# A change to a kernel

A Trainium2 kernel in raw Bass for eight cores. Each change is traced through the code before it is run; then its result is given, and at the end why.

## The inputs

From the reference program:

~~~python
kernel_name = 'mk_macaron_d1_jaxref_1024_4acb8f'
def setup_inputs(seed: int = 0):
    np.random.seed(seed)
    _w = jnp.asarray
    def _L0_attn_setup():
        import jax, jax.numpy as jnp
        import numpy as np
        N_HEADS = 16
        key = jax.random.key(seed)
        k1, k2 = jax.random.split(key)
        B, N, D = (2, 2048, 1024)
        hidden_states = jax.random.normal(k1, (B, N, D), dtype=jnp.float32)
        std = 0.02 / np.sqrt(2.0 * 24 * D)
        queries_weight = jax.random.normal(k2, (D, D), dtype=jnp.float32) * std
        return {'hidden_states': hidden_states, 'queries_weight': queries_weight}
    _L0_attn_in = _L0_attn_setup()
    def _L0_ffn_setup():
        import jax, jax.numpy as jnp
        import numpy as np
        B, N, D = (4, 2048, 1024)
        SPARSITY = 0.01
        key = jax.random.key(seed)
        k1, k2, k3 = jax.random.split(key, 3)
        x = jax.random.normal(k1, (B, N, D), dtype=jnp.float32)
        spatial = jax.random.normal(k2, (D, D), dtype=jnp.float32) * 0.02
        freq = jnp.fft.fft(spatial, axis=-1)
        k = int(D * SPARSITY)
        mag = jnp.abs(freq)
        kth = jax.lax.top_k(mag, k)[0][:, -1:]
        w_sparse = jnp.where(mag >= kth, freq, 0.0 + 0j)
        bias = jax.random.normal(k3, (D,), dtype=jnp.float32) * 0.01
        return {'x': x, 'w_freq_real': jnp.real(w_sparse).astype(jnp.float32), 'w_freq_imag': jnp.imag(w_sparse).astype(jnp.float32), 'bias': bias}
    _L0_ffn_in = _L0_ffn_setup()
    _d = {
        "L0_attn_hidden_states": _L0_attn_in["hidden_states"],
        "L0_attn_queries_weight": _L0_attn_in["queries_weight"],
        "L0_ffn_w_freq_real": _L0_ffn_in["w_freq_real"],
        "L0_ffn_w_freq_imag": _L0_ffn_in["w_freq_imag"],
        "L0_ffn_bias": _L0_ffn_in["bias"],
    }
    _x0 = _d["L0_attn_hidden_states"]
    _d["L0_attn_hidden_states"] = jax.random.normal(jax.random.fold_in(jax.random.key(seed), 1), (8, 4096, 1024), dtype=_x0.dtype)
    del _x0
    return _d
~~~

## The kernel

This version passes the check below. Parts that the changes do not touch are left out, as marked.

~~~python
import contextlib
import numpy as np
import concourse.bass as bass
import concourse.mybir as mybir
from concourse.bass_utils import run_bass_kernel_spmd
F32 = mybir.dt.float32
F16 = mybir.dt.float16
F32R = mybir.dt.float32r
BF16 = mybir.dt.bfloat16
AF = mybir.ActivationFunctionType
ALU = mybir.AluOpType
AX = mybir.AxisListType
D = 1024
T = 4096
NG = T // 128
NP = NG // 2
NH = 16
EPS = 1e-5
SPL = 128.0
SPH = 80.0
WS = 256.0
QK = 1.0 / 512.0
VS = 8.0
VA = (1.0 - 1.0 / (VS * VS)) ** 0.5
TINY = 1e-36
TS = 4096.0
NSLOT = 6
RING = [(1, 0), (1, 1)]
# ... lines 29 to 32 left out
RPOS = {item: i + 2 for i, item in enumerate(RING)}
BANKS = [0, 1, 4, 5, 2, 3, 6, 7]
GSLOT = {(0, 0): 0, (1, 0): 512, (1, 1): 1024, (0, 1): 1536}
def build_program():
    nc = bass.Bass("TRN2", target_bir_lowering=False)
    d_x = nc.dram_tensor("x", [T, D], F32, kind="ExternalInput")
    d_wq = nc.dram_tensor("wq", [D, D], F32, kind="ExternalInput")
    d_wra = nc.dram_tensor("wra", [512, D], F32, kind="ExternalInput")
    d_wrb = nc.dram_tensor("wrb", [512, D], F32, kind="ExternalInput")
    d_wia = nc.dram_tensor("wia", [512, D], F32, kind="ExternalInput")
    d_wib = nc.dram_tensor("wib", [512, D], F32, kind="ExternalInput")
    d_row0 = nc.dram_tensor("row0", [1, 2 * D], F32, kind="ExternalInput")
    d_bias = nc.dram_tensor("bias", [D], F32, kind="ExternalInput")
    d_tab = nc.dram_tensor("tab", [D, 1024], F16, kind="ExternalInput")
    d_mask = nc.dram_tensor("mask128", [128, 128], F32, kind="ExternalInput")
    d_id = nc.dram_tensor("ident", [128, 128], F32, kind="ExternalInput")
    d_out = nc.dram_tensor("out", [T, D], F32, kind="ExternalOutput")
    with contextlib.ExitStack() as S0:
        E0 = S0.enter_context
        with contextlib.ExitStack() as S2:
            ps_all = S2.enter_context(nc.psum_tensor("ps_all", [128, 4096], F32))
        ps_T = E0(nc.psum_tensor("ps_T", [128, 1024], F32))
        ps_A = [E0(nc.psum_tensor("ps_A0", [128, 1024], F32)),
                E0(nc.psum_tensor("ps_A1", [128, 1024], F32))]
        ps_S = E0(nc.psum_tensor("ps_S", [128, 512], F32))
        ps_B = E0(nc.psum_tensor("ps_B", [128, 512], F32))
        def sem(name):
            return E0(nc.semaphore(name))
# ... lines 61 to 89 left out
        m_qx = sem("m_qx")
# ... lines 91 to 98 left out
        m_mv = {k: sem("m_mv%d" % k) for k in (1, 2, 3)}
        m_ve = {k: sem("m_ve%d" % k) for k in (1, 2, 3)}
        m_rs = {k: sem("m_rs%d" % k) for k in (1, 2, 3)}
        m_n = {k: sem("m_n%d" % k) for k in (1, 2, 3)}
        m_b = {k: sem("m_b%d" % k) for k in (1, 3)}
        m_t = {k: sem("m_t%d" % k) for k in (1, 2, 3)}
        m_pu = {k: sem("m_pu%d" % k) for k in (1, 2, 3)}
# ... lines 106 to 125 left out
        s_ones = E0(nc.sbuf_tensor("s_ones", [128, 128], F32))
        smask = E0(nc.sbuf_tensor("smask", [128, 128], F32))
        sid = E0(nc.sbuf_tensor("sid", [128, 128], F32))
        gq = E0(nc.sbuf_tensor("gq", [128, 16], F32))
        sexp = E0(nc.sbuf_tensor("sexp", [128, 2], F32))
        snv = E0(nc.sbuf_tensor("snv", [128, 2], F32))
        scal = E0(nc.sbuf_tensor("scal", [128, 12], F32))
        bnst = {k: [E0(nc.sbuf_tensor("bnst%d%d" % (k, j), [128, 12], F32)) for j in range(2)]
                for k in (1, 2, 3)}
        mv = {k: [E0(nc.sbuf_tensor("mv%d%d" % (k, j), [128, 4], F32)) for j in range(2)]
              for k in (1, 2, 3)}
        rstd = {k: [E0(nc.sbuf_tensor("rstd%d%d" % (k, j), [128, 2], F32)) for j in range(2)]
                for k in (1, 2, 3)}
        with contextlib.ExitStack() as S1:
            E1 = S1.enter_context
            tst = E1(nc.sbuf_tensor("tst", [128, 8192], F16))
            fold = E1(nc.sbuf_tensor("fold", [128, 2048], F32))
            gf = E1(nc.sbuf_tensor("gf", [128, 2048], F32))
            tU = E1(nc.sbuf_tensor("tU", [128, 4096], F32R))
            tV = E1(nc.sbuf_tensor("tV", [128, 4096], F32R))
            gX = E1(nc.sbuf_tensor("gX", [128, 8192], F32R))
            gY = E1(nc.sbuf_tensor("gY", [128, 8192], F32R))
            with contextlib.ExitStack() as S4:
                row0 = S4.enter_context(nc.sbuf_tensor("row0_sb", [1, 2048], F32))
            uX = [E1(nc.sbuf_tensor("uX0", [128, 4096], F32R))]
            uY = [E1(nc.sbuf_tensor("uY0", [128, 4096], F32R))]
            with contextlib.ExitStack() as S4:
                E4 = S4.enter_context
                wst = [E4(nc.sbuf_tensor("wst0", [128, 4096], F32)),
                       E4(nc.sbuf_tensor("wst1", [128, 4096], F32))]
            uX.append(E1(nc.sbuf_tensor("uX1", [128, 4096], F32R)))
            uY.append(E1(nc.sbuf_tensor("uY1", [128, 4096], F32R)))
            junk = E1(nc.sbuf_tensor("junk", [128, 2048], F32))
        nA = [E0(nc.sbuf_tensor("nA%d" % j, [128, 1024], F32)) for j in range(2)]
        R = [E0(nc.sbuf_tensor("R%d" % j, [128, 1024], F32)) for j in range(2)]
        with contextlib.ExitStack() as S1:
            wqA = S1.enter_context(nc.sbuf_tensor("wqA", [128, 4096], F32))
        R += [E0(nc.sbuf_tensor("R%d" % j, [128, 1024], F32)) for j in range(2, NSLOT)]
        with contextlib.ExitStack() as S1:
            wqB = S1.enter_context(nc.sbuf_tensor("wqB", [128, 4096], F32))
        qU = E0(nc.sbuf_tensor("qU", [128, 2048], F16))
        qV = E0(nc.sbuf_tensor("qV", [128, 2048], F16))
        E0(nc.sbuf_tensor("pad5", [128, 1024], F32))
        qX = E0(nc.sbuf_tensor("qX", [128, 2048], F16))
        qY = E0(nc.sbuf_tensor("qY", [128, 2048], F16))
        sX = [E0(nc.sbuf_tensor("sX%d" % j, [128, 2048], F16)) for j in range(2)]
        sY = [E0(nc.sbuf_tensor("sY0", [128, 2048], F16))]
        with contextlib.ExitStack() as S1:
            vc = S1.enter_context(nc.sbuf_tensor("vc", [128, 1024], F32))
        sY.append(E0(nc.sbuf_tensor("sY1", [128, 2048], F16)))
        wMX = E0(nc.sbuf_tensor("wMX", [128, 8192], F16))
        with contextlib.ExitStack() as S1:
            vt = S1.enter_context(nc.sbuf_tensor("vt", [128, 2048], F32))
        vU = [E0(nc.sbuf_tensor("vU%d" % j, [128, 1024], F16)) for j in range(2)]
        vV = [E0(nc.sbuf_tensor("vV%d" % j, [128, 1024], F16)) for j in range(2)]
        sU = [E0(nc.sbuf_tensor("sU0", [128, 1024], F16))]
        sV = [E0(nc.sbuf_tensor("sV0", [128, 1024], F16))]
        wMY = E0(nc.sbuf_tensor("wMY", [128, 8192], F16))
        with contextlib.ExitStack() as S1:
            mst = [S1.enter_context(nc.sbuf_tensor("mst%d" % j, [128, 2048], F32))
                   for j in range(2)]
        sM = [E0(nc.sbuf_tensor("sM%d" % j, [128, 1024], F32)) for j in range(2)]
        n2 = [E0(nc.sbuf_tensor("n2%d" % j, [128, 1024], F32)) for j in range(2)]
        wQX = E0(nc.sbuf_tensor("wQX", [128, 8192], F16))
        sU.append(E0(nc.sbuf_tensor("sU1", [128, 1024], F16)))
        sV.append(E0(nc.sbuf_tensor("sV1", [128, 1024], F16)))
        E0(nc.sbuf_tensor("pad2", [128, 3072], F32))
        wQY = E0(nc.sbuf_tensor("wQY", [128, 8192], F16))
        pU = [E0(nc.sbuf_tensor("pU%d" % j, [128, 1024], F16)) for j in range(2)]
        E0(nc.sbuf_tensor("pad3", [128, 1024], F32))
        pV = [E0(nc.sbuf_tensor("pV%d" % j, [128, 1024], F16)) for j in range(2)]
        E0(nc.sbuf_tensor("pad4", [128, 1024], F32))
        pU.append(E0(nc.sbuf_tensor("pU2", [128, 1024], F16)))
        pV.append(E0(nc.sbuf_tensor("pV2", [128, 1024], F16)))
        sqj = E0(nc.sbuf_tensor("sqj", [128, 1024], F32))
        sbias = E0(nc.sbuf_tensor("sbias", [128, 1024], F32))
        block = E0(nc.Block())
        def tile128(buf, ob, j):
            return buf[:, 1024 * ob + 128 * j:1024 * ob + 128 * (j + 1)]
        def qbank(P, half):
            return 1 - half if P == NP - 1 else half
        def bank(i):
            return ps_all[:, 512 * i:512 * (i + 1)]
        def wqsrc(j):
            return (wqB if j < 4 else wqA)[:, 1024 * (j % 4):1024 * (j % 4 + 1)]
        def sc_(m, i):
            return scal[:, 6 * m + i:6 * m + i + 1]
        def sy_load(sy, g):
            sy.dma_start(R[g % NSLOT][:, :], d_x[128 * g:128 * (g + 1), :]
                         ).then_inc(m_dx[g % NSLOT], 16)
        @block.sync
        def _(sy):
            for t in range(4):
                if t >= 2:
                    sy.wait_ge(m_fold, 2 * (t - 1))
                for n, src_ in enumerate((d_wra, d_wrb, d_wia, d_wib)):
                    sy.dma_start(wst[t % 2][:, 1024 * n:1024 * (n + 1)],
                                 src_[128 * t:128 * (t + 1), :]
                                 ).then_inc((m_dwr if n < 2 else m_dwi)[t % 2], 16)
                if t == 0:
                    sy.dma_start(row0[:, :], d_row0.ap()).then_inc(m_drow, 16)
                sy.dma_start(tst[:, 2048 * t:2048 * (t + 1)].rearrange("p (n a) -> p n a", a=1024),
                             d_tab[256 * t:256 * (t + 1), :].rearrange("(n p) a -> p n a", p=128)
                             ).then_inc(m_dtab[t], 16)
            sy.dma_start(smask[:, :], d_mask.ap()).then_inc(m_dsm, 16)
            sy.dma_start(sid[:, :], d_id.ap()).then_inc(m_dsm, 16)
            sy.dma_start(sbias[:, :], d_bias.ap().unsqueeze(0).broadcast_to([128, D])
                         ).then_inc(m_dbias, 16)
            sy.wait_ge(m_tu, 4)
            sy.wait_ge(m_tv, 4)
            for g in range(2):
                sy_load(sy, g)
            sy.wait_ge(m_gx, 8)
            sy.wait_ge(m_gy, 8)
            sy.wait_ge(m_gq, 4)
            for h in range(2):
                for j in range(4):
                    if h:
                        sy.wait_ge(m_qq, j + 1)
                    r0 = 512 * h + 128 * j
                    sy.dma_start(wqA[:, 1024 * j:1024 * (j + 1)], d_wq[r0:r0 + 128, :]
                                 ).then_inc(m_dq[h], 16)
            sy.wait_ge(m_v, 4)
            for j in range(4):
                sy.dma_start(wqB[:, 1024 * j:1024 * (j + 1)], d_wq[128 * j:128 * (j + 1), :]
                             ).then_inc(m_dq[2], 16)
            sy.wait_ge(m_qx, 4)
            sy.wait_ge(m_qy, 4)
            for g in range(2, NSLOT):
                sy_load(sy, g)
            for g in range(NG - 1):
                sy.wait_ge(m_e[3], g + 1)
                sy.dma_start(d_out[128 * g:128 * (g + 1), :], R[g % NSLOT][:, :]
                             ).then_inc(m_do[g % NSLOT], 16)
                if g + NSLOT < NG:
                    sy.wait_ge(m_do[g % NSLOT], 16 * (g // NSLOT + 1))
                    sy_load(sy, g + NSLOT)
            for h in range(2):
                sy.wait_ge(m_eh, h + 1)
                sy.dma_start(d_out[128 * (NG - 1):T, 512 * h:512 * (h + 1)],
                             R[(NG - 1) % NSLOT][:, 512 * h:512 * (h + 1)]
                             ).then_inc(m_doh, 16)
            for s in range(NSLOT):
                sy.wait_ge(m_do[s], 16 * len(range(s, NG - 1, NSLOT)))
            sy.wait_ge(m_doh, 32)
            sy.wait_ge(m_dsm, 32)
            sy.wait_ge(m_dbias, 16)
        def gp_scales(gp, m, undo):
# ... lines 274 to 280 left out
            gp.tensor_scalar(sc_(m, 2), sc_(m, 0), WS * (SPH - 1.0), None,
                             op0=ALU.mult).then_inc(m_sc[m], 1)
            gp.tensor_scalar(sc_(m, 3), sc_(m, 0), WS * SPH, None,
                             op0=ALU.mult).then_inc(m_sc[m], 1)
            gp.tensor_scalar(sc_(m, 4), sc_(m, 1), undo / WS, None,
                             op0=ALU.mult).then_inc(m_sc[m], 1)
        def gp_rstd(gp, k, g):
            gp.wait_ge(m_mv[k], g + 1)
            if g >= 2:
                gp.wait_ge(m_n[k], g - 1)
            r2 = rstd[k][g % 2]
            if k == 1:
                gp.tensor_scalar(r2[:, 0:1], mv[k][g % 2][:, 1:2], EPS, None,
                                 op0=ALU.add).then_inc(m_ve[k], 1)
            else:
                vs2 = VS * VS if k == 2 else 1.0
                gp.tensor_scalar(r2[:, 0:1], mv[k][g % 2][:, 3:4], 1.0 / D / vs2, EPS / vs2,
                                 op0=ALU.mult, op1=ALU.add).then_inc(m_ve[k], 1)
            gp.wait_ge(m_ve[k], g + 1)
            gp.tensor_tensor(r2[:, 1:2], r2[:, 0:1], sexp[:, 0:1], op=ALU.pow).then_inc(m_rs[k], 1)
        def gp_bias(gp, k, g):
            r = R[g % NSLOT]
            gp.wait_ge(m_n[k], g + 1)
            gp.tensor_tensor(r[:, :], r[:, :], sbias[:, :], op=ALU.add).then_inc(m_b[k], 1)
        @block.gpsimd
        def _(gp):
            gp.memset(s_ones[:, :], 1.0).then_inc(m_ones, 1)
            gp.memset(sexp[:, 0:1], -0.5).then_inc(m_exp, 1)
            gp.memset(sexp[:, 1:2], 0.5).then_inc(m_exp, 1)
            gp.wait_ge(m_exp, 2)
            gp_rstd(gp, 1, 0)
            gp_rstd(gp, 1, 1)
            gp_scales(gp, 0, 0.5)
            gp.wait_ge(m_bh, 1)
            gp.wait_ge(m_my, 2)
            gp_bias(gp, 1, 0)
            gp.wait_ge(m_my, 4)
            gp_bias(gp, 1, 1)
            gp_scales(gp, 1, 1.0 / QK)
            gp.wait_ge(m_v, 4)
            for j in range(2):
                gp.memset(sU[j][:, :], 0.0).then_inc(m_sz, 1)
                gp.memset(sV[j][:, :], 0.0).then_inc(m_sz, 1)
            gp_rstd(gp, 2, 0)
            for P in range(NP):
                a, b, a1, b1, a2, b2 = [2 * P - 2 + i for i in range(6)]
                gp_rstd(gp, 2, b1)
                if P < NP - 1:
                    gp_rstd(gp, 1, a2)
                if P:
                    gp.wait_ge(m_n[2], b1 + 1)
                    gp_bias(gp, 3, b)
                if P < NP - 1:
                    gp_rstd(gp, 1, b2)
                    gp.wait_ge(m_n[1], b2 + 1)
                    gp_bias(gp, 1, a2)
                    gp_bias(gp, 1, b2)
                gp_rstd(gp, 3, a1)
                if P < NP - 1:
                    gp_rstd(gp, 2, a2)
                    gp.wait_ge(m_n[2], a2 + 1)
                gp_bias(gp, 3, a1)
                gp_rstd(gp, 3, b1)
            gp_bias(gp, 3, NG - 1)
        def pe_transpose(pe, k, g, src):
            pe.wait_ge(m_n[k], g + 1)
            for i in range(8):
                last = pe.matmul(ps_T[:, 128 * i:128 * (i + 1)], src[:, 128 * i:128 * (i + 1)],
                                 sid[:, :], is_transpose=True,
                                 start=(i % 4 == 0), stop=(i % 4 == 3))
            last.then_inc(m_t[k], 1)
        def pe_t_read(pe, k, g):
            pe.wait_ge(m_pu[k], g + 1)
            pe.wait_ge(m_pv[k], g + 1)
        def pe_ffn(pe, k, g, a, parts):
            i = RPOS[k, g] % 3
            for part in parts:
                if part == 0:
                    pe.wait_ge(m_pu[k], g + 1)
                if part == 4:
                    pe.wait_ge(m_pv[k], g + 1)
                plane, w = ((pU[i], wMX), (pV[i], wMY))[part // 4]
                for kb in range(2 * (part % 4), 2 * (part % 4) + 2):
                    for h in range(2):
                        last = pe.matmul(ps_A[a][:, 512 * h:512 * (h + 1)],
                                         plane[:, 128 * kb:128 * (kb + 1)],
                                         w[:, 1024 * kb + 512 * h:1024 * kb + 512 * (h + 1)],
                                         start=(part == 0 and kb == 0),
                                         stop=(part == 7 and kb == 7))
                if part == 7:
                    last.then_inc(m_f[k], 1)
        def pe_ffn_halves(pe, g, a):
            i = RPOS[3, g] % 3
            pe.wait_ge(m_pu[3], g + 1)
            for h in range(2):
                for n, (plane, w) in enumerate(((pU[i], wMX), (pV[i], wMY))):
                    if n == 1 and h == 0:
                        pe.wait_ge(m_pv[3], g + 1)
                    for kb in range(8):
                        last = pe.matmul(ps_A[a][:, 512 * h:512 * (h + 1)],
                                         plane[:, 128 * kb:128 * (kb + 1)],
                                         w[:, 1024 * kb + 512 * h:1024 * kb + 512 * (h + 1)],
                                         start=(n == 0 and kb == 0), stop=(n == 1 and kb == 7))
                last.then_inc(m_fh, 1)
        def pe_first(pe, g, blocks, opens, closes):
            i = RPOS[1, g] % 3
            if opens:
                pe.wait_ge(m_pu[1], g + 1)
            for n, (plane, w) in enumerate(((pU[i], wMX), (pV[i], wMY))):
                if opens and n:
# ... lines 391 to 400 left out
        def pe_query(pe, P, blocks):
            for ob in blocks:
                slot = ps_A[qbank(P, ob // 4)][:, 256 * (ob % 4):256 * (ob % 4 + 1)]
                for kb in range(8):
                    pe.matmul(slot, tile128(wQX, kb, ob), qU[:, 256 * kb:256 * (kb + 1)],
                              start=(kb == 0), stop=False)
                if P == 0 and ob == 0:
                    pe.wait_ge(m_pv[2], 2)
                    pe.wait_ge(m_qy, 8)
                for kb in range(8):
                    last = pe.matmul(slot, tile128(wQY, kb, ob), qV[:, 256 * kb:256 * (kb + 1)],
                                     start=False, stop=(kb == 7))
                if ob % 2:
                    last.then_inc(m_q, 1)
        def pe_score(pe, g, w):
            P, j = g // 2, g % 2
            dst = ps_T
            pe.wait_ge(m_px, 4 * P + 2 * w + 2)
            pe.wait_ge(m_py, 4 * P + 2 * w + 2)
            for p in range(4 * w, 4 * w + 4):
                t0 = 256 * p + 128 * j
                for n, (kk, qq) in enumerate(((qU, qX), (qV, qY))):
                    for half in range(2):
                        c0 = 512 * half + 128 * (p % 4)
                        rows = slice(64 * half, 64 * half + 64)
                        last = pe.matmul(dst[:, c0:c0 + 128], kk[rows, t0:t0 + 128],
                                         qq[rows, t0:t0 + 128],
                                         start=(p % 4 == 0 and n == 0), stop=(p % 4 == 3 and n == 1),
                                         tile_position=(64 * half, 0), skip_group_check=True)
            last.then_inc(m_s, 1)
# ... lines 431 to 474 left out
        def _(pe):
# ... lines 476 to 496 left out
            for at in range(4):
# ... lines 498 to 507 left out
                for i, (n, x, y) in enumerate(order):
                    if at == 2 and i == 2:
                        pe_t_read(pe, 1, 0)
                    if at == 3 and i == 3:
                        pe.wait_ge(m_vt, 6)
                        pe.wait_ge(m_qq, 8)
                        pe.matmul(ps_A[0][:, 0:8], s_ones[:, :], gq[:, 8:16], start=True,
                                  stop=True).then_inc(m_nm, 1)
                    if at == 0 and i < 2:
                        pe.wait_ge(m_ux, 8 + BANKS.index(n) + 1)
                        pe.wait_ge(m_uy, 8 + BANKS.index(n) + 1)
                    if at == 0 and i == 2:
# ... lines 520 to 523 left out
                        pe.matmul(ps_all[:, 3584:3588], s_ones[:, :], gq[:, 0:4], start=True,
                                  stop=True).then_inc(m_nm, 1)
                    b = bank(4 * (at % 2) + n)
                    for r in range(4 * y, 4 * y + 4):
# ... lines 528 to 549 left out
            for P in range(NP - 1):
# ... lines 551 to 563 left out
                    pe_ffn(pe, 3, b, 1, range(4))
                if P:
                    pe_t_read(pe, 2, b1)
                    pe_transpose(pe, 1, a2, nA[0])
                    pe_ffn(pe, 3, b, 1, range(4, 8))
                    pe.wait_ge(m_e[3], a + 1)
                else:
                    pe.wait_ge(m_pu[2], 2)
                    pe.wait_ge(m_qx, 8)
                    pe.wait_ge(m_e[1], 1)
                pe_query(pe, P, (0, 1))
                if P:
                    pe_t_read(pe, 1, a2)
                    pe_transpose(pe, 1, b2, nA[1])
                else:
                    pe_transpose(pe, 1, a2, nA[0])
                pe_query(pe, P, (2, 3))
                if P:
                    pe.wait_ge(m_e[3], b + 1)
                else:
                    pe_t_read(pe, 1, a2)
                    pe_transpose(pe, 1, b2, nA[1])
                    pe.wait_ge(m_e[1], b1 + 1)
                pe_query(pe, P, (4,))
                pe_t_read(pe, 1, b2)
                pe_score(pe, a1, 0)
                pe_query(pe, P, (5, 6))
                pe.wait_ge(m_ma, 4 * P + 1)
# ... lines 592 to 616 left out
            P = NP - 1
# ... lines 618 to 657 left out
            pe_ffn(pe, 3, a1, 0, range(4, 8))
            pe.wait_ge(m_e[3], NG - 2)
            pe_ffn_halves(pe, b1, 1)
        def sc_round(se, k, g):
            se.wait_ge(m_t[k], g + 1)
            if k == 2:
                t3 = ps_T[:, :].rearrange("p (f q) -> p f q", q=128)
                u3 = qU[:, :].rearrange("p (f q) -> p f q", q=256)
                q0 = 128 * (g % 2)
                if g >= 2:
                    se.wait_ge(m_q, 4 * (g // 2))
                    se.wait_ge(m_s, 4 * (g // 2))
                else:
                    se.wait_ge(m_qy, 6)
                se.activation(u3[:, :, q0:q0 + 128], t3, AF.Copy,
                              scale=1.0 / SPH).then_inc(m_pu[2], 1)
                if g >= 2:
                    se.wait_ge(m_o, 2 * (g - 1))
                se.activation(vU[g % 2][:, :], n2[g % 2][:, :], AF.Copy,
                              scale=VA / VS).then_inc(m_vu, 1)
                return
            i = RPOS[k, g]
            if i >= 5:
                kk, gg = RING[i - 5]
                se.wait_ge(m_f[kk], gg + 1)
            se.activation(pU[i % 3][:, :], ps_T[:, :], AF.Copy,
                          scale=1.0 / SPH).then_inc(m_pu[k], 1)
        def sc_query(se, P, b):
            se.wait_ge(m_q, 4 * P + b + 1)
            if P:
                se.wait_ge(m_o, 4 * P)
            se.activation(qX[:, 512 * b:512 * (b + 1)],
                          ps_A[qbank(P, b // 2)][:, 512 * (b % 2):512 * (b % 2 + 1)], AF.Copy,
                          scale=QK / VS * (SPH - 1.0)).then_inc(m_px, 1)
        def sc_score(se, g, w):
            n = 4 * (g // 2) + 2 * w + g % 2
            se.wait_ge(m_ma, n + 1)
            if g >= 2:
                se.wait_ge(m_o, 2 * (g - 1))
            se.activation(sX[g % 2][:, 1024 * w:1024 * (w + 1)], sM[n % 2][:, :], AF.Copy,
                          scale=VA / VS).then_inc(m_ax, 1)
        def sc_state(se, g):
            se.wait_ge(m_st, g + 1)
            if g:
                se.wait_ge(m_o, 2 * g)
            else:
                se.wait_ge(m_sz, 4)
            s4 = sU[(g + 1) % 2][:, :].rearrange("p (f h c) -> p f h c", h=2, c=64)
            for half in range(2):
                rows = slice(64 * half, 64 * half + 64)
                se.activation(s4[rows, :, half, :],
                              ps_S[rows, :].rearrange("p (f c) -> p f c", c=64),
                              AF.Copy, scale=1.0 / SPH).then_inc(m_su, 1)
        def sc_var(se, k, g):
            m = mv[k][g % 2]
            if g >= 2:
                se.wait_ge(m_n[k], g - 1)
            if k == 2:
                se.wait_ge(m_e[1], g + 1)
                se.activation(m[:, 2:3], m[:, 0:1], AF.Copy, scale=-1.0 / D).then_inc(m_mu[2], 1)
            else:
                se.wait_ge(m_e[2], 2 * g + 2)
# ... lines 720 to 722 left out
            se.activation(sqj[:, :], R[g % NSLOT][:, :], AF.Square, bias=m[:, 2:3],
                          accum_out=m[:, 3:4]).then_inc(m_mv[k], 1)
        def sc_table(se, t, plane):
            r0 = 4 * (t // 2) + t % 2
            dst, done = ((tU, m_tu), (tV, m_tv))[plane]
            se.wait_ge(m_dtab[t], 16)
            se.activation(dst[:, :].rearrange("p (r a) -> p r a", a=512)[:, r0:r0 + 3:2, :],
                          tst[:, 2048 * t:2048 * (t + 1)].rearrange(
                              "p (n a) -> p n a", a=1024)[:, :, 512 * plane:512 * (plane + 1)],
                          AF.Copy, scale=1.0 / TS).then_inc(done, 1)
        def sc_spec(se, t):
            for n, (sem_g, count) in enumerate(((m_gc, 2 * t + 2), (m_gs, 2 * t + 3))):
                se.wait_ge(sem_g, count)
                se.activation(gX[:, 2048 * t + 1024 * n:2048 * t + 1024 * (n + 1)],
                              gf[:, 1024 * n:1024 * (n + 1)], AF.Copy,
                              scale=SPL - 1.0).then_inc(m_gx, 1)
        def sc_specsum(se, t):
            if t:
                se.wait_ge(m_gq, t)
            se.activation(junk[:, :], gf[:, :], AF.Square,
                          accum_out=gq[:, t:t + 1]).then_inc(m_gq, 1)
        def sc_u(se, x, steps):
            for i in steps:
                b = BANKS[i]
                se.wait_ge(m_u, 8 * x + i + 1)
                if x:
                    se.wait_ge(m_fold, 8)
                else:
                    se.wait_ge(m_gs, 3)
                se.activation(uX[x][:, 512 * b:512 * (b + 1)], bank(b), AF.Copy,
                              scale=SPL - 1.0).then_inc(m_ux, 1)
        def sc_qsum(se, j):
            if j:
                se.wait_ge(m_qq, j)
            se.activation(junk[:, 1024:2048], wqA[:, 1024 * (j % 4):1024 * (j % 4 + 1)], AF.Square,
                          accum_out=gq[:, 8 + j:9 + j]).then_inc(m_qq, 1)
        @block.scalar
        def _(se):
# ... lines 761 to 811 left out
            for i, j in enumerate((4, 5, 6, 7, 0, 1, 2, 3)):
                if j == 0:
                    se.wait_ge(m_dq[2], 64)
                se.activation(wQX[:, 1024 * j:1024 * (j + 1)], wqsrc(j),
                              AF.Copy, scale=sc_(1, 2)).then_inc(m_qx, 1)
                if i == 5:
                    sc_var(se, 2, 0)
# ... lines 819 to 850 left out
        def ve_stats(ve, g):
            r, st = R[g % NSLOT], bnst[1][g % 2]
            ve.wait_ge(m_dx[g % NSLOT], 16 * (g // NSLOT + 1))
            for h in range(2):
                ve.bn_stats(st[:, 6 * h:6 * h + 6], r[:, 512 * h:512 * (h + 1)]
                            ).then_inc(m_bn[1], 1)
            ve.wait_ge(m_bn[1], 2 * g + 2)
            ve.bn_aggr(mv[1][g % 2][:, 0:2], st[:, :].rearrange("p (c s) -> p c s", s=6)
                       ).then_inc(m_mv[1], 1)
        def ve_norm(ve, k, g, dst):
            ve.wait_ge(m_mv[k], g + 1)
            ve.wait_ge(m_rs[k], g + 1)
            m = mv[k][g % 2]
            if k == 1:
                ve.tensor_scalar(dst[:, :], R[g % NSLOT][:, :], m[:, 0:1],
                                 rstd[k][g % 2][:, 1:2], op0=ALU.subtract,
                                 op1=ALU.mult).then_inc(m_n[k], 1)
            else:
                ve.tensor_scalar(dst[:, :], R[g % NSLOT][:, :], m[:, 2:3],
                                 rstd[k][g % 2][:, 1:2], op0=ALU.add,
                                 op1=ALU.mult).then_inc(m_n[k], 1)
        def ve_rest(ve, k, g):
            ve.wait_ge(m_pu[k], g + 1)
            if k == 2:
                q0 = 128 * (g % 2)
                t3 = ps_T[:, :].rearrange("p (f q) -> p f q", q=128)
                u3 = qU[:, :].rearrange("p (f q) -> p f q", q=256)
                v3 = qV[:, :].rearrange("p (f q) -> p f q", q=256)
                ve.scalar_tensor_tensor(v3[:, :, q0:q0 + 128],
                                        u3[:, :, q0:q0 + 128], 1.0 - SPH, t3,
                                        op0=ALU.mult, op1=ALU.add).then_inc(m_pv[2], 1)
                return
            i = RPOS[k, g] % 3
            ve.scalar_tensor_tensor(pV[i][:, :], pU[i][:, :], 1.0 - SPH,
                                    ps_T[:, :], op0=ALU.mult,
                                    op1=ALU.add).then_inc(m_pv[k], 1)
        def ve_value(ve, g):
            ve.wait_ge(m_vu, g + 1)
            if g >= 2:
                ve.wait_ge(m_o, 2 * (g - 1))
            ve.scalar_tensor_tensor(vV[g % 2][:, :], vU[g % 2][:, :], -VS * VA,
                                    n2[g % 2][:, :], op0=ALU.mult,
                                    op1=ALU.add).then_inc(m_vv, 1)
        def ve_ffn(ve, k, g, a):
            r = R[g % NSLOT]
            ve.wait_ge(m_b[k], g + 1)
            ve.wait_ge(m_f[k], g + 1)
            if k == 1:
                if g >= 2:
                    ve.wait_ge(m_mu[2], g - 1)
                ve.scalar_tensor_tensor(r[:, :], ps_A[a][:, :], sc_(0, 4), r[:, :], op0=ALU.mult,
                                        op1=ALU.add, accum_out=mv[2][g % 2][:, 0:1]
                                        ).then_inc(m_e[1], 1)
            else:
                ve.scalar_tensor_tensor(r[:, :], ps_A[a][:, :], sc_(0, 4), r[:, :], op0=ALU.mult,
                                        op1=ALU.add).then_inc(m_e[3], 1)
        def ve_query(ve, P, b):
            ve.wait_ge(m_px, 4 * P + b + 1)
            ve.scalar_tensor_tensor(qY[:, 512 * b:512 * (b + 1)],
                                    ps_A[qbank(P, b // 2)][:, 512 * (b % 2):512 * (b % 2 + 1)],
                                    QK / VS * SPH,
                                    qX[:, 512 * b:512 * (b + 1)], op0=ALU.mult,
                                    op1=ALU.subtract).then_inc(m_py, 1)
        def ve_mask(ve, g, w):
            src = ps_T
            n = 4 * (g // 2) + 2 * w + g % 2
            ve.wait_ge(m_s, n + 1)
            if n >= 2:
                ve.wait_ge(m_ax, n - 1)
                ve.wait_ge(m_ay, n - 1)
            ve.tensor_tensor(sM[n % 2][:, :].rearrange("p (h q) -> p h q", q=128),
                             src[:, :].rearrange("p (h q) -> p h q", q=128),
                             smask[:, :].unsqueeze(1).broadcast_to([128, 8, 128]),
                             op=ALU.mult).then_inc(m_ma, 1)
        def ve_score(ve, g, w):
            n = 4 * (g // 2) + 2 * w + g % 2
            ve.wait_ge(m_ma, n + 1)
            ve.wait_ge(m_ax, n + 1)
            ve.scalar_tensor_tensor(sY[g % 2][:, 1024 * w:1024 * (w + 1)],
                                    sX[g % 2][:, 1024 * w:1024 * (w + 1)], -VS * VA,
                                    sM[n % 2][:, :], op0=ALU.mult,
                                    op1=ALU.add).then_inc(m_ay, 1)
        def ve_state(ve, g):
            u4 = sU[(g + 1) % 2][:, :].rearrange("p (f h c) -> p f h c", h=2, c=64)
            v4 = sV[(g + 1) % 2][:, :].rearrange("p (f h c) -> p f h c", h=2, c=64)
            for half in range(2):
                rows = slice(64 * half, 64 * half + 64)
                ve.wait_ge(m_su, 2 * g + half + 1)
                ve.scalar_tensor_tensor(v4[rows, :, half, :], u4[rows, :, half, :], 1.0 - SPH,
                                        ps_S[rows, :].rearrange("p (f c) -> p f c", c=64),
                                        op0=ALU.mult, op1=ALU.add).then_inc(m_sv, 1)
        def ve_att(ve, g, w):
            r = R[g % NSLOT][:, 512 * w:512 * (w + 1)]
            ve.wait_ge(m_o, 2 * g + w + 1)
            if g >= 2:
                ve.wait_ge(m_mu[3], g - 1)
            ve.scalar_tensor_tensor(r, ps_B[:, :], sc_(1, 4), r, op0=ALU.mult,
                                    op1=ALU.add, accum_out=mv[3][g % 2][:, w:w + 1]
                                    ).then_inc(m_e[2], 1)
        def ve_wq(ve, i):
            j = (4, 5, 6, 7, 0, 1, 2, 3)[i]
            ve.wait_ge(m_dq[2] if j < 4 else m_dq[1], 64)
            ve.wait_ge(m_qx, i + 1)
            ve.scalar_tensor_tensor(wQY[:, 1024 * j:1024 * (j + 1)], wqsrc(j), sc_(1, 3),
                                    wQX[:, 1024 * j:1024 * (j + 1)],
                                    op0=ALU.mult, op1=ALU.subtract).then_inc(m_qy, 1)
        def ve_pairs(ve, t):
            w = wst[t % 2]
            f3 = fold[:, :].rearrange("p (h m c) -> p h m c", h=2, m=2)
            a3 = w[:, :].rearrange("p (n h c) -> p n h c", n=4, h=2)
            if t:
                ve.wait_ge(m_gs, 2 * t + 1)
            ve.wait_ge(m_dwr[t % 2], 32 * (t // 2 + 1))
            ve.tensor_tensor(f3[:, :, 0, :], a3[:, 0, :, :], a3[:, 1, :, :],
                             op=ALU.add).then_inc(m_fold, 1)
            ve.wait_ge(m_dwi[t % 2], 32 * (t // 2 + 1))
            ve.tensor_tensor(f3[:, :, 1, :], a3[:, 2, :, :], a3[:, 3, :, :],
                             op=ALU.subtract).then_inc(m_fold, 1)
# ... lines 969 to 988 left out
        def ve_grest(ve, t):
            for n in range(2):
                g0 = 2048 * t + 1024 * n
                ve.wait_ge(m_gx, 2 * t + n + 1)
                ve.scalar_tensor_tensor(gY[:, g0:g0 + 1024], gf[:, 1024 * n:1024 * (n + 1)], SPL,
                                        gX[:, g0:g0 + 1024].bitcast(F32),
                                        op0=ALU.mult, op1=ALU.subtract).then_inc(m_gy, 1)
        def ve_urest(ve, x, steps):
            for i in steps:
                b = BANKS[i]
                ve.wait_ge(m_ux, 8 * x + i + 1)
                ve.scalar_tensor_tensor(uY[x][:, 512 * b:512 * (b + 1)], bank(b), SPL,
                                        uX[x][:, 512 * b:512 * (b + 1)].bitcast(F32),
                                        op0=ALU.mult, op1=ALU.subtract).then_inc(m_uy, 1)
        @block.vector
        def _(ve):
# ... lines 1005 to 1026 left out
            for at in range(4):
# ... lines 1028 to 1047 left out
                ve.tensor_tensor(m2[:, 1024:2048], vt[:, 0:1024], vt[:, 1024:2048],
                                 op=ALU.subtract).then_inc(m_mf, 1)
                if at == 2:
                    ve.wait_ge(m_nm, 2)
                    ve.tensor_reduce(snv[:, 1:2], ps_A[0][:, 0:8], axis=AX.X,
                                     op=ALU.add).then_inc(m_nv, 1)
                for n in range(2):
# ... lines 1055 to 1058 left out
                    ve.scalar_tensor_tensor(wMY[:, 1024 * ab:1024 * (ab + 1)],
                                            m2[:, 1024 * n:1024 * (n + 1)], sc_(0, 3),
                                            wMX[:, 1024 * ab:1024 * (ab + 1)],
                                            op0=ALU.mult, op1=ALU.subtract).then_inc(m_my, 1)
            ve.wait_ge(m_dsm, 32)
            ve.wait_ge(m_sc[1], 6)
# ... lines 1065 to 1068 left out
            for P in range(NP):
                a, b, a1, b1, a2, b2 = [2 * P - 2 + i for i in range(6)]
                more = P < NP - 1
                if P:
# ... lines 1073 to 1075 left out
                    if more:
                        ve_stats(ve, a2)
                    ve.wait_ge(m_t[2], b + 1)
                    ve_norm(ve, 2, b1, n2[1])
                else:
# ... lines 1081 to 1094 left out
                        ve_rest(ve, 2, b1)
                    ve_ffn(ve, 3, a, 0)
                if more:
                    if P:
                        ve.wait_ge(m_t[3], a + 1)
                    else:
                        ve.wait_ge(m_t[1], 1)
                    ve_norm(ve, 1, a2, nA[0])
                if P and more:
                    ve_rest(ve, 2, b1)
                ve_value(ve, b1)
                if more:
                    ve_stats(ve, b2)
                    ve_rest(ve, 1, a2)
                    if P:
                        ve.wait_ge(m_t[3], b + 1)
                    else:
                        ve.wait_ge(m_t[1], 2)
                    ve_norm(ve, 1, b2, nA[1])
                    if P:
                        ve_ffn(ve, 3, b, 1)
                ve_query(ve, P, 0)
                if more:
                    ve_rest(ve, 1, b2)
# ... lines 1119 to 1132 left out
                if more:
                    ve_ffn(ve, 1, a2, 0)
                    ve_att(ve, b1, 0)
                    ve.wait_ge(m_t[1], a2 + 1)
                    ve_norm(ve, 3, a1, nA[0])
                    ve_state(ve, b1)
                    ve.wait_ge(m_t[2], a1 + 1)
                    ve_norm(ve, 2, a2, n2[0])
                    ve_att(ve, b1, 1)
                    ve_rest(ve, 3, a1)
                    ve.wait_ge(m_t[1], b2 + 1)
                    ve_norm(ve, 3, b1, nA[1])
                else:
                    ve_att(ve, b1, 0)
# ... lines 1147 to 1152 left out
            ve_ffn(ve, 3, NG - 2, 0)
            ve.wait_ge(m_b[3], NG)
            for h in range(2):
                r = R[(NG - 1) % NSLOT][:, 512 * h:512 * (h + 1)]
                ve.wait_ge(m_fh, h + 1)
                ve.scalar_tensor_tensor(r, ps_A[1][:, 512 * h:512 * (h + 1)], sc_(0, 4), r,
                                        op0=ALU.mult, op1=ALU.add).then_inc(m_eh, 1)
    return nc
_DFT_CACHE = {}
# ... lines 1162 to 1179 left out
def kernel(L0_attn_hidden_states, L0_attn_queries_weight,
# ... lines 1181 to 1198 left out
    shared = {
        "wq": wq, "bias": bias, "tab": cc["tab"], "mask128": cc["mask"], "ident": cc["ident"],
        "wra": np.ascontiguousarray(wra), "wrb": np.ascontiguousarray(wrb),
        "wia": np.ascontiguousarray(wia), "wib": np.ascontiguousarray(wib),
        "row0": np.ascontiguousarray(row0),
    }
    in_maps = []
    for b in range(8):
        in_maps.append({"x": np.ascontiguousarray(x[b]), **shared})
    res = run_bass_kernel_spmd(nc, in_maps, core_ids=list(range(8)))
    out = np.empty((8, T, D), dtype=np.float32)
    for b in range(8):
# ... lines 1211 to 1213 left out
~~~

## The check

Each version is built for the chip and then run in the instruction-level simulator with its race detector on. The run must end, and the outputs must be finite and agree with the reference within bounds. A version can fail by a data race, a semaphore race, a deadlock, NaN or inf, wrong values, a read of memory that it has not written, or a refusal by the build. The simulator fills memory that was never written with NaN and refuses most reads of bytes that still belong to an earlier tile.

## Change 1, to the kernel above

~~~diff
--- before.py
+++ after.py
@@ -36,6 +36,7 @@
 def build_program():
     nc = bass.Bass("TRN2", target_bir_lowering=False)
     d_x = nc.dram_tensor("x", [T, D], F32, kind="ExternalInput")
+    d_xt = nc.dram_tensor("xt", [T, D], F32, kind="ExternalInput")
     d_wq = nc.dram_tensor("wq", [D, D], F32, kind="ExternalInput")
     d_wra = nc.dram_tensor("wra", [512, D], F32, kind="ExternalInput")
     d_wrb = nc.dram_tensor("wrb", [512, D], F32, kind="ExternalInput")
@@ -99,6 +100,10 @@
         m_mv = {k: sem("m_mv%d" % k) for k in (1, 2, 3)}
         m_ve = {k: sem("m_ve%d" % k) for k in (1, 2, 3)}
         m_rs = {k: sem("m_rs%d" % k) for k in (1, 2, 3)}
+        m_dt = [sem("m_dt%d" % i) for i in range(2)]
+        m_dg = sem("m_dg")
+        m_rb = sem("m_rb")
+        m_xr = sem("m_xr")
         m_n = {k: sem("m_n%d" % k) for k in (1, 2, 3)}
         m_b = {k: sem("m_b%d" % k) for k in (1, 3)}
         m_t = {k: sem("m_t%d" % k) for k in (1, 2, 3)}
@@ -136,6 +141,7 @@
               for k in (1, 2, 3)}
         rstd = {k: [E0(nc.sbuf_tensor("rstd%d%d" % (k, j), [128, 2], F32)) for j in range(2)]
                 for k in (1, 2, 3)}
+        dg = E0(nc.sbuf_tensor("dg", [128, 256], F32))
         with contextlib.ExitStack() as S1:
             E1 = S1.enter_context
             tst = E1(nc.sbuf_tensor("tst", [128, 8192], F16))
@@ -165,7 +171,7 @@
             wqB = S1.enter_context(nc.sbuf_tensor("wqB", [128, 4096], F32))
         qU = E0(nc.sbuf_tensor("qU", [128, 2048], F16))
         qV = E0(nc.sbuf_tensor("qV", [128, 2048], F16))
-        E0(nc.sbuf_tensor("pad5", [128, 1024], F32))
+        xT = [E0(nc.sbuf_tensor("xT0", [128, 1024], F32))]
         qX = E0(nc.sbuf_tensor("qX", [128, 2048], F16))
         qY = E0(nc.sbuf_tensor("qY", [128, 2048], F16))
         sX = [E0(nc.sbuf_tensor("sX%d" % j, [128, 2048], F16)) for j in range(2)]
@@ -192,7 +198,7 @@
         E0(nc.sbuf_tensor("pad2", [128, 3072], F32))
         wQY = E0(nc.sbuf_tensor("wQY", [128, 8192], F16))
         pU = [E0(nc.sbuf_tensor("pU%d" % j, [128, 1024], F16)) for j in range(2)]
-        E0(nc.sbuf_tensor("pad3", [128, 1024], F32))
+        xT.append(E0(nc.sbuf_tensor("xT1", [128, 1024], F32)))
         pV = [E0(nc.sbuf_tensor("pV%d" % j, [128, 1024], F16)) for j in range(2)]
         E0(nc.sbuf_tensor("pad4", [128, 1024], F32))
         pU.append(E0(nc.sbuf_tensor("pU2", [128, 1024], F16)))
@@ -213,6 +219,8 @@
         def sy_load(sy, g):
             sy.dma_start(R[g % NSLOT][:, :], d_x[128 * g:128 * (g + 1), :]
                          ).then_inc(m_dx[g % NSLOT], 16)
+        def sy_xt(sy, g):
+            sy.dma_start(xT[g % 2][:, :], d_xt[128 * g:128 * (g + 1), :]).then_inc(m_dt[g % 2], 16)
         @block.sync
         def _(sy):
             for t in range(4):
@@ -253,7 +261,12 @@
             sy.wait_ge(m_qy, 4)
             for g in range(2, NSLOT):
                 sy_load(sy, g)
+                if g < 4:
+                    sy_xt(sy, g)
             for g in range(NG - 1):
+                if g >= 2 and g + 2 < NG:
+                    sy.wait_ge(m_xr, g - 1)
+                    sy_xt(sy, g + 2)
                 sy.wait_ge(m_e[3], g + 1)
                 sy.dma_start(d_out[128 * g:128 * (g + 1), :], R[g % NSLOT][:, :]
                              ).then_inc(m_do[g % NSLOT], 16)
@@ -349,6 +362,12 @@
                                  sid[:, :], is_transpose=True,
                                  start=(i % 4 == 0), stop=(i % 4 == 3))
             last.then_inc(m_t[k], 1)
+        def pe_spread(pe, g):
+            pe.wait_ge(m_dg, 2 * (g - 1))
+            pe.matmul(ps_T[:, 0:256], s_ones[:, :], dg[:, :], start=True,
+                      stop=True).then_inc(m_rb, 1)
+        def pe_spread_read(pe, g):
+            pe.wait_ge(m_n[1], g + 1)
         def pe_t_read(pe, k, g):
             pe.wait_ge(m_pu[k], g + 1)
             pe.wait_ge(m_pv[k], g + 1)
@@ -564,7 +583,7 @@
                     pe_ffn(pe, 3, b, 1, range(4))
                 if P:
                     pe_t_read(pe, 2, b1)
-                    pe_transpose(pe, 1, a2, nA[0])
+                    pe_spread(pe, a2)
                     pe_ffn(pe, 3, b, 1, range(4, 8))
                     pe.wait_ge(m_e[3], a + 1)
                 else:
@@ -573,19 +592,19 @@
                     pe.wait_ge(m_e[1], 1)
                 pe_query(pe, P, (0, 1))
                 if P:
-                    pe_t_read(pe, 1, a2)
-                    pe_transpose(pe, 1, b2, nA[1])
+                    pe_spread_read(pe, a2)
+                    pe_spread(pe, b2)
                 else:
-                    pe_transpose(pe, 1, a2, nA[0])
+                    pe_spread(pe, a2)
                 pe_query(pe, P, (2, 3))
                 if P:
                     pe.wait_ge(m_e[3], b + 1)
                 else:
-                    pe_t_read(pe, 1, a2)
-                    pe_transpose(pe, 1, b2, nA[1])
+                    pe_spread_read(pe, a2)
+                    pe_spread(pe, b2)
                     pe.wait_ge(m_e[1], b1 + 1)
                 pe_query(pe, P, (4,))
-                pe_t_read(pe, 1, b2)
+                pe_spread_read(pe, b2)
                 pe_score(pe, a1, 0)
                 pe_query(pe, P, (5, 6))
                 pe.wait_ge(m_ma, 4 * P + 1)
@@ -659,7 +678,8 @@
             pe.wait_ge(m_e[3], NG - 2)
             pe_ffn_halves(pe, b1, 1)
         def sc_round(se, k, g):
-            se.wait_ge(m_t[k], g + 1)
+            direct = k == 1 and g >= 2
+            se.wait_ge(m_n[1] if direct else m_t[k], g + 1)
             if k == 2:
                 t3 = ps_T[:, :].rearrange("p (f q) -> p f q", q=128)
                 u3 = qU[:, :].rearrange("p (f q) -> p f q", q=256)
@@ -680,7 +700,8 @@
             if i >= 5:
                 kk, gg = RING[i - 5]
                 se.wait_ge(m_f[kk], gg + 1)
-            se.activation(pU[i % 3][:, :], ps_T[:, :], AF.Copy,
+            src = nA[g % 2] if direct else ps_T
+            se.activation(pU[i % 3][:, :], src[:, :], AF.Copy,
                           scale=1.0 / SPH).then_inc(m_pu[k], 1)
         def sc_query(se, P, b):
             se.wait_ge(m_q, 4 * P + b + 1)
@@ -869,6 +890,25 @@
                 ve.tensor_scalar(dst[:, :], R[g % NSLOT][:, :], m[:, 2:3],
                                  rstd[k][g % 2][:, 1:2], op0=ALU.add,
                                  op1=ALU.mult).then_inc(m_n[k], 1)
+        def ve_diag(ve, g):
+            m, r = mv[1][g % 2], rstd[1][g % 2]
+            ve.wait_ge(m_mv[1], g + 1)
+            ve.wait_ge(m_rs[1], g + 1)
+            if g > 2:
+                ve.wait_ge(m_rb, g - 2)
+            ve.tensor_scalar(dg[:, 0:128], sid[:, :], r[:, 1:2], None,
+                             op0=ALU.mult).then_inc(m_dg, 1)
+            ve.tensor_scalar(dg[:, 128:256], sid[:, :], r[:, 1:2], m[:, 0:1],
+                             op0=ALU.mult, op1=ALU.mult).then_inc(m_dg, 1)
+        def ve_normt(ve, g):
+            dst = nA[g % 2][:, :].rearrange("p (k q) -> p k q", q=128)
+            x3 = xT[g % 2][:, :].rearrange("p (k q) -> p k q", q=128)
+            ve.wait_ge(m_rb, g - 1)
+            ve.wait_ge(m_dt[g % 2], 16 * (g // 2))
+            ve.tensor_tensor(dst, x3, ps_T[:, 0:128].unsqueeze(1).broadcast_to([128, 8, 128]),
+                             op=ALU.mult).then_inc(m_xr, 1)
+            ve.tensor_tensor(dst, dst, ps_T[:, 128:256].unsqueeze(1).broadcast_to([128, 8, 128]),
+                             op=ALU.subtract).then_inc(m_n[1], 1)
         def ve_rest(ve, k, g):
             ve.wait_ge(m_pu[k], g + 1)
             if k == 2:
@@ -881,8 +921,9 @@
                                         op0=ALU.mult, op1=ALU.add).then_inc(m_pv[2], 1)
                 return
             i = RPOS[k, g] % 3
+            src = nA[g % 2] if k == 1 and g >= 2 else ps_T
             ve.scalar_tensor_tensor(pV[i][:, :], pU[i][:, :], 1.0 - SPH,
-                                    ps_T[:, :], op0=ALU.mult,
+                                    src[:, :], op0=ALU.mult,
                                     op1=ALU.add).then_inc(m_pv[k], 1)
         def ve_value(ve, g):
             ve.wait_ge(m_vu, g + 1)
@@ -1095,24 +1136,26 @@
                         ve_rest(ve, 2, b1)
                     ve_ffn(ve, 3, a, 0)
                 if more:
+                    ve_diag(ve, a2)
+                if P and more:
+                    ve_rest(ve, 2, b1)
+                if more:
                     if P:
                         ve.wait_ge(m_t[3], a + 1)
                     else:
                         ve.wait_ge(m_t[1], 1)
-                    ve_norm(ve, 1, a2, nA[0])
-                if P and more:
-                    ve_rest(ve, 2, b1)
+                    ve_normt(ve, a2)
                 ve_value(ve, b1)
                 if more:
                     ve_stats(ve, b2)
                     ve_rest(ve, 1, a2)
+                    ve_diag(ve, b2)
                     if P:
+                        ve_ffn(ve, 3, b, 1)
                         ve.wait_ge(m_t[3], b + 1)
                     else:
                         ve.wait_ge(m_t[1], 2)
-                    ve_norm(ve, 1, b2, nA[1])
-                    if P:
-                        ve_ffn(ve, 3, b, 1)
+                    ve_normt(ve, b2)
                 ve_query(ve, P, 0)
                 if more:
                     ve_rest(ve, 1, b2)
@@ -1133,14 +1176,14 @@
                 if more:
                     ve_ffn(ve, 1, a2, 0)
                     ve_att(ve, b1, 0)
-                    ve.wait_ge(m_t[1], a2 + 1)
+                    ve.wait_ge(m_pu[1], a2 + 1)
                     ve_norm(ve, 3, a1, nA[0])
                     ve_state(ve, b1)
                     ve.wait_ge(m_t[2], a1 + 1)
                     ve_norm(ve, 2, a2, n2[0])
                     ve_att(ve, b1, 1)
                     ve_rest(ve, 3, a1)
-                    ve.wait_ge(m_t[1], b2 + 1)
+                    ve.wait_ge(m_pu[1], b2 + 1)
                     ve_norm(ve, 3, b1, nA[1])
                 else:
                     ve_att(ve, b1, 0)
@@ -1204,7 +1247,9 @@
     }
     in_maps = []
     for b in range(8):
-        in_maps.append({"x": np.ascontiguousarray(x[b]), **shared})
+        xt = x[b].reshape(NG, 128, 8, 128).transpose(0, 3, 2, 1).reshape(T, D)
+        in_maps.append({"x": np.ascontiguousarray(x[b]), "xt": np.ascontiguousarray(xt),
+                        **shared})
     res = run_bass_kernel_spmd(nc, in_maps, core_ids=list(range(8)))
     out = np.empty((8, T, D), dtype=np.float32)
     for b in range(8):
~~~

### Trace

1. Hunks in order.
- A new input `d_xt` is declared.
- Semaphores `m_dt[0..1]`, `m_dg`, `m_rb` and `m_xr` are added.
- `dg` [128,256] F32 is added.
- `pad5` becomes `xT[0]` and `pad3` becomes `xT[1]`.
- `sy_xt` loads xT: twice in the prelude, and later in the store loop behind `m_xr`.
- `pe_spread` and `pe_spread_read` replace the transposes of norm 1 for g>=2, in ps_T[:,0:256].
- `sc_round` and `ve_rest` read `nA` when k is 1 and g>=2.
- `ve_diag` and `ve_normt` replace `ve_norm(1,...)`, and `ve_ffn(3,b,1)` moves up.
- Two waits on `m_t[1]` become waits on `m_pu[1]`.
- The host builds `xt`.

2. Arithmetic and layout. `xt` has axes (g, c, k, q), so xT holds x[q, 128k+c] at partition c, column 128k+q. That is what the transpose delivered. A ones matrix times diag(v) gives v[q] in every partition, so ps_T holds rstd in columns 0:128 and mean·rstd in 128:256. x·rstd minus mean·rstd is the norm. Each `tensor_tensor` has one PSUM input, which the Trainium skill's PSUM page allows.

3. Space. Before the change, the stack after the small tensors ends with sbias at 204 KiB = 208896 bytes. The printed small tensors come to about 2.1 to 2.5 KB with padding, and dg adds 1024. The sum is about 212416 against about 212,800 bytes. It fits on the printed terms; lines 106 to 125 are left out.

4. Counts for the spread. At g=2 `pe_spread` waits `m_dg` >= 2, and `ve_diag(2)` gives 2. At g=3 it waits 4, and at g=31 it waits 60; each diag gives two. `ve_diag(3)` waits `m_rb` >= 1, so the earlier matmul has read dg before the overwrite. `ve_normt(g)` waits `m_rb` >= g-1, which is its own spread.

5. ps_T ownership. `pe_spread(a2)` follows `pe_t_read(2, b1)` when P>0. `pe_spread(b2)` follows `pe_spread_read(a2)`, whose `m_n[1]` increment comes from the second tensor_tensor of `ve_normt`. `pe_score(a1,0)` follows `pe_spread_read(b2)`. No two engines meet in those banks; `pe.wait_ge(m_n[1], g + 1)` closes it.

6. Who owned the bytes of xT0 earlier? Offsets are counted from the start of nA. nA takes 0 to 8K, R0 and R1 8K to 16K, and R2 to R5 16K to 32K, on top of the freed wqA. `wqB` (16 KiB) then opens at 32K and is released, so qU lies at 32K to 36K, qV at 36K to 40K, xT0 at 40K to 44K and qX at 44K to 48K. wqB column block j occupies 32K+4K·j, so xT0 is exactly block j=2. The passing code agrees: `sc_round(2, 0)` waits `m_qy` >= 6 before writing qU, which covers the reads of j=0 and j=1. pad5 kept j=2 untouched.

7. When is block j=2 read, and when is xT0 first written? The scalar loop order is 4,5,6,7,0,1,2,3, so j=2 is i=6: its activation makes `m_qx` 7, and `ve_wq(6)` makes `m_qy` 7. Sync waits only `m_qx` >= 4 and `m_qy` >= 4, which covers j=4..7 in wqA. It then runs `sy_load(2)` and `sy_xt(sy, 2)`. Nothing before that DMA waits for `m_qx` or `m_qy` 7, or for `m_dq[2]`. So the xT0 load is unordered with the reads of wqB j=2 by ScalarE and VectorE. It is also unordered with the wqB load into the same bytes: that load was issued earlier on the same queue, and the Trainium skill's DMA page says two DMAs there are not ordered without the completion semaphore. This is a data race during setup.

8. xT1 starts at 180K. In the setup layout that offset falls inside uY1 (from 176K). Its readers belong to the stage of matmuls counted by `m_v` >= 4, awaited by sync. Some lines of that stage are left out, so no finding rests here.

9. Is the second op of `ve_normt` ordered after the first? The first writes dst and increments `m_xr`; the second reads dst at once. VectorE never waits for `m_xr`. The Vector page states that the DRAIN does not make a same-engine read-after-write safe. The passing code waits in like places, for example `ve.wait_ge(m_bn[1], 2 * g + 2)` before `bn_aggr`. This is a second race, at g=2 and at every later g.

10. nA reuse. `ve_norm(3, a1, nA[0])` now waits `m_pu[1]` >= a2+1, so ScalarE's read is over. The VectorE read in `ve_rest(1, a2)` is covered by the wait of `ve_ffn(1, a2, 0)` for `m_f[1]`, whose matmuls waited for `m_pv[1]` >= a2+1. Norms 1 for g=0 and 1 still use transposes, so the waits `m_t[1]` 1 and 2 are met.

11. Can the xT loads arrive in time? At P=1, a2=4 and `ve_normt(4)` waits `m_dt[0]` >= 32, which needs `sy_xt(4)`. Sync issues it in the g=2 trip, after the g=1 trip's `sy.wait_ge(m_e[3], 2)`. The second `m_e[3]` increment is `ve_ffn(3, b, 1)` with b=1, which stands behind `ve_normt(4)` on VectorE. Only `ve_ffn(3, 0, 0)` came before it, so `m_e[3]` is 1. VectorE waits for sync and sync for VectorE: a cycle on every schedule, at P=1.

12. Ranking. The overwrite of wqB block 2 by the xT0 load has no ordering edge on any schedule and is met in setup. The unordered pair in `ve_normt(2)` follows at P=0. The cycle of step 11 is equally certain but only reached at P=1. The forecast is a data race, reported before the deadlock can show.

Verdict before the run: it fails with a data race (chance of passing: 2 in 100).

### Result

The version failed with a data race.

~~~text
RaceCondition: Single-core race (core 0)
WRITE(xT0) without proper synchronization with prior op READ(wqB) which is Activation instruction #68, but this WRITE is only synchronized with Activation instructions through #63. The current op is SDMA packets on HWDGE queue of SP (qSPDynamicHW) engines 0,1,2,3,4,5,6,7,8,9,10,11,12,13,14,15 (#39 on engine 0).
Prior Instruction I-10744 : ACT Activation out=[dt.float16@wQX_set+2048:[[8192, 128], [1, 1024]]] in=[dt.float32@wqB_set+2048:[[4096, 128], [1, 1024]], 0, dt.float32@scal_set+8:[[12, 128], [1, 1]], 0] func=ActivationFunctionType.Copy  update:S[m_qx]++1
Current Instruction I-99 :  SP DMACopy out=[dt.float32@xT0_set:[[1024, 128], [1, 1024]]] in=[dt.float32@xt_set+262144:[[1024, 128], [1, 1024]]] queue=qSPDynamicHW mode=Copy oob_is_err=True cce_op=AluOpType.bypass single_packet=False ant_dge_precooked=True  update:S[m_dt0]+=16
~~~

## Trying a fix

Step 7 found this fault: ScalarE #68 reads wqB block 2 (offset 2048) while sync knows ScalarE only through #63. The xT0 load must wait for counts 7 of `m_qx` and `m_qy`. Steps 9 and 11 name two further faults, mended too.

~~~diff
--- before.py
+++ after.py
@@ -262,10 +262,12 @@
             for g in range(2, NSLOT):
                 sy_load(sy, g)
-                if g < 4:
-                    sy_xt(sy, g)
+            sy.wait_ge(m_qx, 7)
+            sy.wait_ge(m_qy, 7)
+            for g in range(2, 4):
+                sy_xt(sy, g)
             for g in range(NG - 1):
-                if g >= 2 and g + 2 < NG:
-                    sy.wait_ge(m_xr, g - 1)
-                    sy_xt(sy, g + 2)
+                if g >= 1 and g + 3 < NG:
+                    sy.wait_ge(m_xr, g)
+                    sy_xt(sy, g + 3)
                 sy.wait_ge(m_e[3], g + 1)
                 sy.dma_start(d_out[128 * g:128 * (g + 1), :], R[g % NSLOT][:, :]
@@ -908,4 +910,5 @@
             ve.tensor_tensor(dst, x3, ps_T[:, 0:128].unsqueeze(1).broadcast_to([128, 8, 128]),
                              op=ALU.mult).then_inc(m_xr, 1)
+            ve.wait_ge(m_xr, g - 1)
             ve.tensor_tensor(dst, dst, ps_T[:, 128:256].unsqueeze(1).broadcast_to([128, 8, 128]),
                              op=ALU.subtract).then_inc(m_n[1], 1)
~~~

Count 7 covers both readers of block 2, and through them its load. The R loads stay ahead of the new waits. Trip g now loads xT for g+3 after `m_xr` g, so `ve_normt(4)` is fed before sync waits for `m_e[3]` 2; trips 1 to 28 load 4 to 31. The in-place pair waits for its own count. The remaining risk is in left-out lines: the ScalarE order and the last readers of uY1 under xT1. Chance of passing: 83 in 100.

The patched version passed the check.

The pass confirms that the three mends together leave no race or deadlock that the check finds; it proves no mend alone, and the patched version was not run on a chip. The patch cures the fault and keeps the change. The xT0 load needs the waits for 7. The xT1 load now stands behind them too, although xT1 lies at 180K, outside `wqB`, so it gives up its overlap with the reads of `wqB` blocks 0 to 2. The left-out lines were named as a risk only.

## Why change 1 failed

Rule, from the code and the message: where no drain or barrier stands between, a DMA into reused SBUF needs a wait that covers the last reads of those bytes by the compute engines. Before the change `pad5` was never written, and the R2 to R5 loads reuse `wqA`, which the waits of 4 cover.

Two rules for the faults that steps 9 and 11 found and no run showed alone: an op that reads what the op before it on VectorE wrote needs a wait that covers that op, or an explicit drain, and a load must be issued before its queue waits for a count that depends on that load. The old `ve_norm` was one op, so it had no such pair, and it read R, which trip g of the store loop loads for g+6, well ahead of its reader.

The result on a chip could be wrong: values of `xt` could replace rows of `wq` before they become `wQX` and `wQY`. Not run on a chip.

The trace in hindsight. Steps 6 and 7 decided it, and they hold. The message confirms the ScalarE pair; the VectorE read and the pending `wqB` load that step 7 adds are not named.

Steps 9 and 11 named further faults, which no run reported. The patched version has neither: it waits for `m_xr` between the two ops of `ve_normt`, and it issues `sy_xt(4)` in trip 1, before that trip waits for `m_e[3]` 2. Step 8 left xT1 open on left-out lines; the patched version leaves xT1 in its place and passed, though its first load now also waits for the counts of 7, so the pass does not show that `m_v` alone would have protected it.

To carry over. When a pad in an overlapping SBUF layout becomes a live DMA target, find which earlier buffer held those bytes, and compare the semaphore count its last reader gives with the count awaited before the DMA.
